# A change to a kernel

A Trainium2 kernel in raw Bass. Each change is traced through the code before it is run; then its result is given, and at the end why.

## The inputs

From the reference program:

~~~python
kernel_name = 'mk_gps_d2_gnn_r8_ede1a0'
~~~

The reference program's inputs, by name, type and shape:

~~~text
x: float32 [384, 1024]
src: int32 [12288]
dst: int32 [12288]
edge_type_5: int32 [12288]
L0_gnn_edge_type_weights: float32 [4]
L0_gnn_wq: float32 [1024, 1024]
L0_gnn_bq: float32 [1024]
L0_gnn_wk: float32 [1024, 1024]
L0_gnn_bk: float32 [1024]
L0_gnn_wv: float32 [1024, 1024]
L0_gnn_bv: float32 [1024]
L0_gnn_wiq: float32 [1024, 1024]
L0_gnn_biq: float32 [1024]
L0_gnn_wik: float32 [1024, 1024]
L0_gnn_bik: float32 [1024]
L0_gnn_wiv: float32 [1024, 1024]
L0_gnn_biv: float32 [1024]
L0_gnn_wo: float32 [1024, 1024]
L0_gnn_bo: float32 [1024]
L0_mix_beta: float32 [16]
L0_mix_Wq: float32 [1024, 1024]
L0_mix_bq: float32 [1024]
L0_mix_Wk: float32 [1024, 1024]
L0_mix_bk: float32 [1024]
L0_mix_Wv: float32 [1024, 1024]
L0_mix_bv: float32 [1024]
L0_mix_Wo: float32 [1024, 1024]
L0_mix_bo: float32 [1024]
L0_ffn_wqkv: float32 [24, 1024]
L0_ffn_w1: float32 [8, 704, 1024]
L0_ffn_w2: float32 [8, 1024, 352]
L1_gnn_W: float32 [1024, 1024]
L1_gnn_a: float32 [1, 2048]
L1_mix_W_Q: float32 [1024, 1024]
L1_mix_W_K: float32 [1024, 1024]
L1_mix_W_V: float32 [1024, 1024]
L1_mix_W_fc: float32 [1024, 1024]
L1_mix_gamma: float32 [1024]
L1_mix_beta: float32 [1024]
L1_ffn_centroids: float32 [8, 1024]
L1_ffn_w1: float32 [8, 1024, 512]
L1_ffn_b1: float32 [8, 512]
L1_ffn_w2: float32 [8, 512, 1024]
L1_ffn_b2: float32 [8, 1024]
L1_ffn_gamma: float32 [8, 1024]
L1_ffn_beta: float32 [8, 1024]
~~~

## The kernel

This version passes the check below. Parts that the changes do not touch are left out, as marked.

~~~python
from contextlib import ExitStack
import numpy as np
import concourse.bass as bass
from concourse import mybir
F32 = mybir.dt.float32
F16 = mybir.dt.float16
BF16 = mybir.dt.bfloat16
I32 = mybir.dt.int32
U32 = mybir.dt.uint32
ALU = mybir.AluOpType
ACT = mybir.ActivationFunctionType
AX = mybir.AxisListType
# ... lines 13 to 29 left out
SLOTS = 8
# ... lines 31 to 68 left out
PR_KV = 2 * NB
PR_NUM = PR_KV + 8
# ... lines 71 to 73 left out
class RouteSems:
    def __init__(self, sem, tag):
# ... lines 76 to 78 left out
        self.slots = sem(tag + "slots")
# ... lines 80 to 113 left out
def program(nc, x, stream, c32, c16, cols_d, edges_d, erows_d, up0_d, dn0_d, wqkv_d, cent_d,
            bo_g, bo_m, a_lr, gam_d, bet_d, b2_d,
            xs, ys, yo, keys_d, w_lo, w_hi, n_lo, n_hi, out):
    with ExitStack() as ctx:
# ... lines 118 to 121 left out
        ring = sb("ring", [P, SLOTS, 1024])
# ... lines 123 to 168 left out
        bank = [ctx.enter_context(nc.psum_tensor(f"bank{i}", [P, 512], F32)) for i in range(8)]
# ... lines 170 to 193 left out
        landed = [sem(f"landed{r}") for r in range(SLOTS)]
# ... lines 195 to 212 left out
        dstep = sem("dstep")
# ... lines 214 to 253 left out
        block_done = sem("block_done")
# ... lines 255 to 257 left out
        product_ready = sem("product_ready")
        product_taken = sem("product_taken")
# ... lines 260 to 275 left out
        S = G[:, 0:4 * NB * N].rearrange("p (u b n) -> p u b n", u=4, b=NB)
# ... lines 277 to 283 left out
        ringf = ring[:].rearrange("p r n -> p (r n)")
# ... lines 285 to 319 left out
        w1_odd = [ring[:, r, :] for r in range(SLOTS)]
# ... lines 321 to 325 left out
        def _(sp):
            for b in range(NB):
                sp.dma_start(xr[:, b, :], x[b * P:(b + 1) * P, :]).then_inc(x_in[b], 16)
            def load(r, c):
                sp.dma_start(ring[:, r, :], stream[c]).then_inc(landed[r], 16)
# ... lines 331 to 391 left out
            def load_w1(i, r):
                if i > 1:
                    sp.wait_ge(landed[r], 16 * (CH_F1 // 8 + i - 1))
                sp.dma_start(w1_of[i][r], stream[CH_F1 + 16 * i + r]).then_inc(landed[r], 16)
# ... lines 396 to 403 left out
            for r in range(SLOTS):
                next_chunk(CH_F1 // 8 - 1, r)
                if r == 3:
                    sp.wait_ge(product_taken, PR_NUM + 1)
# ... lines 408 to 415 left out
            sp.wait_ge(product_taken, PR_NUM + 8)
# ... lines 417 to 569 left out
        def _(act):
# ... lines 571 to 800 left out
            for b in range(NB):
                for half in range(2):
                    if b < NB - 1:
                        act.wait_ge(block_done, D_W + 2 * b + half + 1)
# ... lines 805 to 846 left out
        def _(pe):
# ... lines 848 to 865 left out
            def block_rows(b, slots, lhs, arrived, start, stop, half=1):
                for r in slots:
                    if b == 0:
                        pe.wait_ge(landed[r], arrived)
                    for k in range(2):
                        last = pe.matmul(bank[2 + 3 * half + b][:], lhs(2 * (r % 4) + k, b), ring[:, r, k * 512:(k + 1) * 512],
                                         start=(start and r == slots[0] and k == 0),
                                         stop=(stop and r == slots[-1] and k == 1), skip_group_check=True)
                    if b == NB - 1:
                        last.then_inc(chunk_used, 1)
                if b < NB - 1 and stop:
                    last.then_inc(block_done, 1)
            def chunk_T(r, rhs, free, arrived, to):
                pe.wait_ge(landed[r], arrived)
                pe.wait_ge(t_evicted, free)
                for k in range(KB):
                    last = pe.matmul(bank[to][:, 0:N], ring[:, r, k * P:(k + 1) * P], rhs(k),
                                     start=(k == 0), stop=(k == KB - 1))
                last.then_inc(chunk_used, 1)
            def chunk_N(r, lhs, k0, half, arrived, start, stop, before=None):
                pe.wait_ge(landed[r], arrived)
                for k in range(2):
                    for b in range(NB):
                        if before:
                            before(k, b)
                        last = pe.matmul(bank[2 + 3 * half + b][:], lhs(k0 + k, b),
                                         ring[:, r, k * 512:(k + 1) * 512],
                                         start=(start and k == 0), stop=(stop and k == 1), skip_group_check=True)
# ... lines 894 to 900 left out
            def tok(area):
                v = YT(area)
                return lambda k, b: v[:, k, b * P:(b + 1) * P]
# ... lines 904 to 965 left out
            def apply(p):
# ... lines 967 to 970 left out
                for mb in range(NB):
                    pe.wait_ge(pt_taken, 6 * p + 3 + mb + 1)
                    for a in range(2):
                        h = 2 * p + a
                        last = pe.matmul(bank[7][a * DH:(a + 1) * DH, 0:N], YN(3)[:, mb, h * DH:(h + 1) * DH],
                                         PT[:, 2 * (p % 2) + a, mb, :], start=(mb == 0), stop=(mb == NB - 1),
                                         skip_group_check=True)
# ... lines 978 to 980 left out
            for kk in range(4):
                chunk_N(kk, tok(5), 2 * kk, 0, 16 * (CH_B // 8 + 3), kk == 0, kk == 3)
            pe.wait_ge(t_evicted, T_O)
            scores(0)
            for kk in range(4):
                chunk_N(4 + kk, tok(5), 2 * kk, 1, 16 * (CH_B // 8 + 3), kk == 0, kk == 3)
# ... lines 987 to 1002 left out
            for kk in range(4):
                chunk_N(kk, tok(2), 2 * kk, 0, 16 * (CH_O // 8 + 1), kk == 0, False)
            pe.wait_ge(av_taken, HP)
            for kk in range(4):
                chunk_N(4 + kk, tok(4), 2 * kk, 0, 16 * (CH_O // 8 + 1), False, kk == 3)
# ... lines 1008 to 1024 left out
            block_rows(0, range(0, 4), tok(2), arrived, True, False)
            block_rows(0, gnn_slots, tok(4), arrived, False, True)
            for b in range(1, NB):
                block_rows(b, range(0, 2), tok(2), arrived, True, False)
# ... lines 1029 to 1032 left out
                block_rows(b, range(2, 4), tok(2), arrived, False, False)
                for half in range(2):
                    raw_logits(b - 1, half)
                block_rows(b, gnn_slots, tok(4), arrived, False, True)
# ... lines 1037 to 1051 left out
            def list_rows(R, turns, of, spare):
                keep_busy(3, spare)
                for e in range(turns):
                    if e:
                        keep_busy(1, spare)
                    pe.wait_ge(R.slots, e + 1 if turns == NE else min(e, 1) + 1)
# ... lines 1058 to 1168 left out
                            if kind == 0:
                                down(S, v, kind, G, dnb_over, lambda j: None, False)
                            else:
                                down1(S, v, G)
            def down1(S, v, W):
                pe.wait_ge(S.ht_done, v + 1)
                for kk in range(2):
                    for half in range(2):
                        r = 4 + 2 * kk + half
                        for k in range(2):
                            last = pe.matmul(bank[5 + half][:], hT[:, 2 * kk + k, :],
                                             W[:, r * 1024 + k * 512:r * 1024 + (k + 1) * 512],
                                             start=(kk == 0 and k == 0), stop=(kk == 1 and k == 1),
                                             skip_group_check=True)
                        last.then_inc(S.dn_used, 1)
            for b in range(NB):
                for half in range(2):
                    o = slice(half * 512, (half + 1) * 512)
                    if b == 0:
                        if half:
                            pe.wait_ge(M0.y_done, NE)
                        pe.matmul(last_sums[3 * half][:], late_T[:, 3 * P:4 * P], Yb[:, o], start=True, stop=False)
                        pe.wait_ge(M0.y_done, NE + half)
                    pe.matmul(last_sums[3 * half + b][:], late_T[:, b * P:(b + 1) * P], Xg[:, o], start=(b > 0),
                              stop=True).then_inc(spread_done, 1)
            pe_overflow(R0, O0, 0, 0, ROUNDS)
            def arr(g):
                return lambda r: 16 * (CH_L1 // 8 + g + 1)
            turn_block(T_LN3, 2 * NB, 0)
            for b in range(NB):
                pe.wait_ge(t_evicted, T_LN3 + 2 * b + 2)
                for half in range(2):
                    block_rows(b, range(4 * half, 4 * half + 4), xtok, arr(0)(half), True, True, half)
                    if b == 0:
                        turn_block(T_LN3, 2 * NB, half + 1)
            layer_N(0, xtok, arr(1), lambda half: pe.wait_ge(hkv_done, 2 * NB - 1 + half))
            pe.wait_ge(pe_input, DIAG)
            for b in range(NB):
                last = pe.matmul(bank[0][:, b * P:(b + 1) * P], ones, dg[:, b, :], start=True, stop=True)
            last.then_inc(pe_output, 1)
            layer_N(0, xtok, arr(2), lambda half: pe.wait_ge(hkv_done, N_K + 3 * half + 3))
            pe.wait_ge(pe_input, CETS)
            for b in range(NB):
                for db in range(NB):
                    pe.matmul(bank[1][:, b:b + 1], CET[:, db, b * P:(b + 1) * P], ones[:, 0:1],
                              start=(db == 0), stop=(db == NB - 1))
            h = YN(0)
            for half in range(2):
                pe.wait_ge(hkv_done, N_V + 3 * half + 3)
                for b in range(NB):
                    for db in range(NB):
                        last = pe.matmul(bank[2 + 3 * half + b][:], CET[:, db, b * P:(b + 1) * P],
                                         h[:, db, half * 512:(half + 1) * 512], start=(db == 0), stop=(db == NB - 1))
                    last.then_inc(product_ready, 1)
            K = YN(2)
            for a in range(8):
                if a == 0:
                    pe.wait_ge(product_taken, 1)
                if a >= 2:
                    pe.wait_ge(product_taken, PR_KV + a - 1)
                for b in range(NB):
                    last = pe.matmul(bank[a % 2][:, 0:130], K[:, b, a * P:(a + 1) * P], V1[:, b, a, :],
                                     start=(b == 0), stop=(b == NB - 1))
                last.then_inc(product_ready, 1)
            def attend(a):
                pe.wait_ge(t_evicted, T_Q + a + 1)
                if a < 2:
                    pe.wait_ge(product_taken, PR_KV)
                else:
                    pe.wait_ge(product_taken, PR_NUM + a - 1)
                lower, upper = slice(0, DH), slice(DH, P)
                for to, what, own, other in ((4 + 2 * (a % 2), kvbd, lower, lower), (4 + 2 * (a % 2), kvbd, upper, upper),
                                             (5 + 2 * (a % 2), ksbd, lower, upper), (5 + 2 * (a % 2), ksbd, upper, lower)):
                    last = pe.matmul(bank[to][other, 0:N], what[own, a, other], YT(1)[own, a, :], start=True, stop=True,
                                     skip_group_check=True)
                last.then_inc(product_ready, 1)
            for m in range(KB):
                if m == 0:
                    pe.wait_ge(product_taken, PR_NUM)
                chunk_T(m, lambda k: xnT[:, k, :], T_Q + m - 1, arr(3)(m), m % 2)
# ... lines 1249 to 1271 stand in the diff
                for k in range(4):
                    last = pe.transpose(bank[half][:, k * P:(k + 1) * P],
                                        xr[:, b, (4 * half + k) * P:(4 * half + k + 1) * P], ident)
                last.then_inc(tp_ready, 1)
            def affinities(b, half):
                pe.wait_ge(t_evicted, T_FE + 2 * b + half + 1)
                to = bank[2][:, b * NE:(b + 1) * NE] if b < NB - 1 else bank[5][:, 0:NE]
                for k in range(4 * half, 4 * half + 4):
                    last = pe.matmul(to, xtok(k, b), cent[:, k, :], start=(k == 0), stop=(k == KB - 1))
                if half and b:
                    last.then_inc(pe_output, 1)
            pe.wait_ge(zf_done, 2)
            pe.matmul(bank[5][:, NE:2 * NE], ones, cent_sums, start=True, stop=True).then_inc(pe_output, 1)
            for half in range(2):
                turn_features(half, 0)
            fc_block(2, 0)
            for half in range(2):
                affinities(0, half)
            fc_block(2, 1)
            for half in range(2):
                turn_features(half, 1)
            for half in range(2):
                affinities(1, half)
            keep_busy(6, 3)
            for half in range(2):
                turn_features(half, 2)
            for half in range(2):
                affinities(2, half)
            keep_busy(10, 7)
            rank_rows(R1)
            keep_busy(8, 7)
            def pair_slots(b, i):
                return hslot[:, b, 2 * i:2 * i + 2, :].rearrange("p e n -> p (e n)")
            def select_first_pair(half):
                for k in range(4):
                    for b in range(NB):
                        last = pe.matmul(bank[pair_banks(0)[half]][:, k * P:(k + 1) * P],
                                         YN(3)[:, b, (4 * half + k) * P:(4 * half + k + 1) * P], first_pair[:, b, :],
                                         start=(b == 0), stop=(b == NB - 1))
                last.then_inc(M1s.xt_ready, 1)
            pe.wait_ge(R1.slots, 1)
            pe.wait_ge(xh_ready, NB)
            select_first_pair(0)
            pe.wait_ge(R1.slots, 2)
            for i in range(1, PAIRS):
                for b in range(NB):
                    last = pe.matmul(bank[4][:, i:i + 1], pair_slots(b, i), token[:, b:b + 1],
                                     start=(b == 0), stop=(b == NB - 1))
            last.then_inc(R1.listed, 1)
            select_first_pair(1)
            def turn_slots():
                for n in range(DIRECT):
                    for b in range(NB):
                        last = pe.matmul(bank[5 + n][:, b * P:(b + 1) * P], pair_slots(b, PAIRS - DIRECT + n), id16,
                                         start=True, stop=True)
                    last.then_inc(turned_ready, 1)
            def turn_pair_rows(i):
                if i % 2:
                    pe.wait_ge(odd_gathered, 16 * (i // 2) + 16)
                else:
                    pe.wait_ge(M1s.gathered, 16 * (i // 2))
                if i >= 2:
                    pe.wait_ge(M1s.xt_done, i - 1)
                    pe.wait_ge(upper_done, i - 1)
                for h in range(2):
                    for k in range(4):
                        last = pe.transpose(bank[pair_banks(i)[h]][:, k * P:(k + 1) * P],
                                            Xgs[i % 2][:, (4 * h + k) * P:(4 * h + k + 1) * P], ident)
                    last.then_inc(M1s.xt_ready, 1)
            def up_pair(i):
                if i:
                    pe.wait_ge(M1s.h_ready, i)
                for j in range(4):
                    if j == 0:
                        pe.wait_ge(M1s.xt_done, i + 1)
                    if j == 2:
                        pe.wait_ge(upper_done, i + 1)
                    if i == 0 and j == 3:
                        turn_pair_rows(1)
                    if i:
                        for r in (j, 4 + j):
                            pe.wait_ge(landed[r], 16 * (CH_F1 // 8 + i))
                    elif j == 0:
                        pe.wait_ge(dn_in, 32 * (NE - 1) + 16 * SLOTS)
                    for k in range(2):
                        for a in range(2):
                            last = pe.matmul(bank[2][a * HC:(a + 1) * HC, :],
                                             XgT[i % 2][:, 2 * j + k, a * HC:(a + 1) * HC], w1_of[i][4 * a + j][:, k * 512:(k + 1) * 512],
                                             start=(j == 0 and k == 0), stop=(j == 3 and k == 1),
                                             skip_group_check=True)
                    last.then_inc(M1s.up_used, 1)
            def down_pair(i):
# ... lines 1364 to 1368 left out
                for kk in range(2):
                    for half in range(2):
                        j = 2 * kk + half
                        pe.wait_ge(quarter_in[j], 16 * NE + 32 * i + 32)
                        for k in range(2):
                            for a in range(2):
                                last = pe.matmul(bank[5 + half][a * HC:(a + 1) * HC, :],
# ... lines 1376 to 1378 left out
                                                 skip_group_check=True)
# ... lines 1380 to 1389 left out
            def spread(n, half, b, Yp):
                o = half * 512
                last = pe.matmul(sums[3 * half + b][:], spread_T[n][:, b * P:(b + 1) * P], Yp[:, o:o + 512],
                                 start=(n == 0), stop=(n == DIRECT - 1), skip_group_check=True)
# ... lines 1394 to 1407 left out
        def _(v):
# ... lines 1409 to 1645 left out
            for b in range(NB):
                if b < NB - 1:
                    v.wait_ge(block_done, b + 1)
# ... lines 1649 to 1676 left out
            def route(R, cap):
                v.wait_ge(R.ranked, 1)
                step(stt(posm, bank[2][:, 96:120], 1.0, small(168, 24), ALU.add, ALU.mult))
                one_hot_slots(0, posm).then_inc(R.slots, 1)
# ... lines 1681 to 1684 left out
                for e in range(1, NE):
                    one_hot_slots(e, posm).then_inc(R.slots, 1)
# ... lines 1687 to 1886 left out
            for half in range(2):
                for b in range(NB):
                    v.wait_ge(product_ready, 3 * half + b + 1)
                    ts(t_[:, b, half * 512:(half + 1) * 512], bank[2 + 3 * half + b][:], rsi[:, b:b + 1], None,
                       ALU.mult).then_inc(product_taken, 1)
            v.wait_ge(product_taken, PR_KV)
            ts(Y[:, 5, :], Y[:, 4, :], 0.0, None, ALU.min).then_inc(act_input, 1)
            for a in range(8):
                v.wait_ge(product_ready, PR_KV + a + 1)
                tt(kvbd[:, a, :], bank[a % 2][:, 0:P], bd, ALU.mult)
                ts(ksbd[:, a, :], ones, bank[a % 2][:, P:P + 1], None, ALU.mult).then_inc(product_taken, 1)
# ... lines 1898 to 1903 left out
            for a in range(8):
                v.wait_ge(product_ready, PR_NUM + a + 1)
# ... lines 1906 to 1910 left out
                last.then_inc(product_taken, 1)
# ... lines 1912 to 1926 left out
            def route_pairs():
                v.wait_ge(R1.ranked, 1)
                step(stt(posm, bank[2][:, 96:120], 1.0, small(168, 24), ALU.add, ALU.mult))
                tt(first_pair.rearrange("p b (e n) -> p b e n", e=2),
                   iota[:, 1:HC + 1].unsqueeze(1).unsqueeze(1).to_broadcast([P, NB, 2, HC]),
                   b3(posm)[:, :, 0:2].unsqueeze(3).to_broadcast([P, NB, 2, HC]), ALU.is_equal).then_inc(R1.slots, 1)
                half_slots(2, NE).then_inc(R1.slots, 1)
# ... lines 1934 to 1940 left out
            for b in range(NB):
                for half in range(2):
                    if b < NB - 1:
                        v.wait_ge(block_done, D_FC + 2 * b + half + 1)
# ... lines 1945 to 2039 left out
    I = {k: np.asarray(a) for k, a in inputs.items()}
# ... lines 2041 to 2074 left out
~~~

## The check

Each version is built for the chip and then run in the instruction-level simulator with its race detector on. The run must end, and the outputs must be finite and agree with the reference within bounds. A version can fail by a data race, a semaphore race, a deadlock, NaN or inf, wrong values, a read of memory that it has not written, or a refusal by the build. The simulator fills memory that was never written with NaN and refuses most reads of bytes that still belong to an earlier tile.

## Change 1, to the kernel above

~~~diff
--- before.py
+++ after.py
@@ -1249,23 +1249,24 @@
                 if m:
                     attend(m - 1)
             attend(7)
-            def attended(k):
-                return tok(2)(k, 0)
-            def fc_first_block(half):
-                for r in range(4 * half, 4 * half + 4):
-                    pe.wait_ge(landed[r], arr(4)(r))
-                    if half == 0:
-                        pe.wait_ge(product_taken, PR_NUM + 2 * r + 2)
+            def fc_rows(b, slots):
+                for r in slots:
+                    if b == 0:
+                        pe.wait_ge(landed[r], arr(4)(r))
+                        if r < 4:
+                            pe.wait_ge(product_taken, PR_NUM + 2 * r + 2)
                     for k in range(2):
-                        last = pe.matmul(bank[2 + 3 * half][:], attended(2 * (r % 4) + k), ring[:, r, k * 512:(k + 1) * 512],
-                                         start=(r % 4 == 0 and k == 0), stop=(r % 4 == 3 and k == 1))
-                last.then_inc(block_done, 1)
+                        last = pe.matmul(bank[2 + r // 4 * 3 + b][:], tok(2)(2 * (r % 4) + k, b), ring[:, r, k * 512:(k + 1) * 512],
+                                         start=(r % 4 == 0 and k == 0), stop=(r % 4 == 3 and k == 1),
+                                         skip_group_check=True)
+                    if r % 4 == 3:
+                        last.then_inc(block_done, 1)
             def fc_block(b, half):
                 block_rows(b, range(4 * half, 4 * half + 4), tok(2), 0, True, True, half)
-            for half in range(2):
-                fc_first_block(half)
-            for half in range(2):
-                fc_block(1, half)
+            fc_rows(0, range(0, 3))
+            fc_rows(1, range(0, 2))
+            fc_rows(0, range(3, 8))
+            fc_rows(1, range(2, 8))
             def turn_features(half, b):
                 pe.wait_ge(x2_done, 2 * NB + 2 * b + half + 1)
                 pe.wait_ge(t_evicted, T_FE + 2 * b + half - 1)
~~~

### Trace

1. The diff has one hunk, in the PE stream after `attend(7)`.
   - `attended` and `fc_first_block(half)` go. They did block 0 into `bank[2]` and `bank[5]`, with waits on `landed[r]` and `product_taken` and one `block_done` per half.
   - `fc_rows(b, slots)` comes in. It touches `bank[2 + r // 4 * 3 + b]`, `ring[:, r, :]`, `tok(2)` columns of block b, `landed`, `product_taken` and `block_done`.
   - `fc_block` stays but is no longer called for block 1; the later `fc_block(2, 0)` and `fc_block(2, 1)` stay.
   - The call order becomes block 0 slots 0-2, block 1 slots 0-1, block 0 slots 3-7, block 1 slots 2-7.

2. Bank index by hand. The expression parses as `2 + (r // 4) * 3 + b`. Block 0 gives bank 2 for r=0..3 and bank 5 for r=4..7; block 1 gives bank 3 and bank 6. The old code gave `2 + 3 * half` for block 0 and, through `block_rows`, `2 + 3 * half + b` for block 1. The banks are the same, and each output is a whole [128, 512] F32 bank. The operands are also the same: `tok(2)(2 * (r % 4) + k, b)` against `ring[:, r, k * 512:(k + 1) * 512]`.

3. Accumulation flags. Bank 2 gets r=0 (k=0 start), r=1, r=2, then bank 3 gets r=0 (k=0 start) and r=1, then bank 2 gets r=3 (k=1 stop). Could the start in bank 3 clear the bits of the open sum in bank 2? The Trainium skill's PSUM page limits the clear to the 2 KiB bank holding the output, and these are two banks, so bank 2 keeps its partial sum. Bank 3 resumes at r=2 without a start, after banks 2 and 5 were worked on, and stops at r=3. Banks 5 and 6 each start at r=4, k=0 and stop at r=7, k=1. Every bank receives one start, eight matmuls and one stop. The groups left open carry `skip_group_check=True`, as other interleaved groups in this kernel do.

4. Weight arrival. Block 1 has no `landed` wait, since `if b == 0:` guards it. Its first trip reads slots 0 and 1, after block 0 waited for `landed[0]`, `landed[1]` and `landed[2]` at `arr(4)(r)`. Its last call reads slots 2 to 7, after `fc_rows(0, range(3, 8))` waited for slots 3 to 7. The waits stand on the same PE queue earlier in program order, so every slot that block 1 reads has been waited for.

5. Arrival of the attended values. `tok(2)` index 2*(r%4)+k names feature block a of YT(2), and the vector loop increments `product_taken` once per a. With NB=3, PR_KV=6 and PR_NUM=14. Block 0 waits for 16 at r=0, 18 at r=1, 20 at r=2 and 22 at r=3. Block 1 now reads k 0..3 early, when 20 is already reached, meaning a=0..5 are done; it needs only a=0..3. Its r=2 reads k=4,5 and its r=3 reads k=6,7, both after the wait for 22.
   For r >= 4 there is no wait under `if r < 4:`, but r=3 of block 0 precedes all of those. Could block 1's token columns lag those of block 0? The loop runs over a alone, with one closing increment `last.then_inc(product_taken, 1)`. The body in lines 1906 to 1910 is left out, but a single increment per a is the only signal the old code had for these columns too, and the attend output spans `0:N` for all tokens.

6. Early bank 3 write. Formerly block 1 started after `product_taken` 22; now it can start at 20, while the vector engine may still work on a=6 and a=7. Does that work touch bank 3? `attend(a)` writes banks `4 + 2 * (a % 2)` and `5 + 2 * (a % 2)`: banks 4 and 5 for a=6, banks 6 and 7 for a=7. The corresponding vector reads are therefore in banks 4 to 7.
   The previous contents of bank 3 were the CET product for half 0, b=1, read under `product_ready` 2 and released by `product_taken` 2. PE had already waited for 14 before `chunk_T`, which uses banks 0 and 1. The bank is free on every schedule in the printed code.

7. Banks 5 and 6. Writing bank 5 while a=6 is unread, or bank 6 while a=7 is unread, would be a collision. Block 0 writes bank 5 only from r=4, behind the r=3 wait for 22, which is all eight a. Block 1 writes bank 6 last of all. Both writes come after the vector reads finish.

8. `block_done` order. Consumers wait for `D_FC + 2 * b + half + 1`: offsets 1, 2, 3, 4 for (0,0), (0,1), (1,0), (1,1). The new increments sit at `r % 4 == 3`. The first two calls, slots 0-2 and 0-1, raise none. The call on slots 3-7 raises one at r=3 (block 0, half 0) and one at r=7 (block 0, half 1). The last call raises one at r=3 (block 1, half 0) and one at r=7 (block 1, half 1). Count and order match 1 to 4. The Trainium skill's TensorE page says matmuls complete in program order, so reaching offset 3 also implies bank 3's early rows are complete.

9. Consumers against later writes. After offset 1 the vector engine reads bank 2 while PE goes on in banks 5, 3 and 6; after offset 2 it reads bank 5 while PE is in 3 and 6. Bank 3 is read only after its stop. `turn_features(0, 0)` and `turn_features(1, 0)` use banks 0 and 1 under their own waits, unchanged. No reader shares a bank with a running writer.

10. Ring reuse and deadlock. `block_rows` incremented `chunk_used` only for `b == NB - 1`, so neither the old block 0 and 1 code nor `fc_rows` raises it; the eight increments of block 2 remain and the slots are not released early. The new waits are the old ones in the same relative order, after all of `attend`. The SP waits for `product_taken` 15 and 22 depend on `attend`, already issued. No cycle arises.

11. Removed names. `attended` and `fc_first_block` are not used on any printed line after the hunk; `tok`, `arr` and `fc_block` are still defined before use.

12. Weighing. The riskiest new access is block 1's early write to bank 3 with its early read of YT(2) blocks 0 to 3. It is closed by `pe.wait_ge(product_taken, PR_NUM + 2 * r + 2)` at r=2 of block 0, with bank 3 outside the attend banks. No fault is found, so the forecast is a pass.

Verdict before the run: it passes the check (chance of passing: 96 in 100).

### Result

The version passed the check. It also gave the right result on a Trainium2 chip.

## Why change 1 passed

A near version failed with a data race:

~~~text
PsumBankConflict: PSUM bank conflict (core 0): PE WRITE(bank5) and the earlier DVE READ(bank5) both use PSUM bank 5, partitions 0-31, and nothing orders them: the earlier instruction is DVE instruction #772 and engine PE is only synchronized with DVE instructions through #771.
Prior Instruction I-7536 : DVE TensorScalarPtr wait:S[product_ready]>=21 out=[dt.float32@Y_set+9216:[[18432, 128], [1, 384]]] in=[dt.float32@bank5_set:[[512, 128], [1, 384]], 0.00000001] op0=AluOpType.add reverse0=False op1=AluOpType.bypass reverse1=False apply_transpose=False is_tensor_scalar_addr=False is_scalar_tensor_tensor=False is_tensor_tensor_scan=False negate_second_output=False  update:S[dstep]++1
[cut]
~~~

From that version to this one:

~~~diff
--- before.py
+++ after.py
@@ -1250,13 +1250,12 @@
                     attend(m - 1)
             attend(7)
-            def attended(k):
-                return tok(2)(k, 0)
-            def fc_first_block():
-                for r in (0, 1, 2, 4, 5, 6, 3, 7):
-                    pe.wait_ge(landed[r], arr(4)(r))
-                    if r < 4:
-                        pe.wait_ge(product_taken, PR_NUM + 2 * r + 2)
+            def fc_rows(b, slots):
+                for r in slots:
+                    if b == 0:
+                        pe.wait_ge(landed[r], arr(4)(r))
+                        if r < 4:
+                            pe.wait_ge(product_taken, PR_NUM + 2 * r + 2)
                     for k in range(2):
-                        last = pe.matmul(bank[2 + r // 4 * 3][:], attended(2 * (r % 4) + k), ring[:, r, k * 512:(k + 1) * 512],
+                        last = pe.matmul(bank[2 + r // 4 * 3 + b][:], tok(2)(2 * (r % 4) + k, b), ring[:, r, k * 512:(k + 1) * 512],
                                          start=(r % 4 == 0 and k == 0), stop=(r % 4 == 3 and k == 1),
                                          skip_group_check=True)
@@ -1265,7 +1264,8 @@
             def fc_block(b, half):
                 block_rows(b, range(4 * half, 4 * half + 4), tok(2), 0, True, True, half)
-            fc_first_block()
-            for half in range(2):
-                fc_block(1, half)
+            fc_rows(0, range(0, 3))
+            fc_rows(1, range(0, 2))
+            fc_rows(0, range(3, 8))
+            fc_rows(1, range(2, 8))
             def turn_features(half, b):
                 pe.wait_ge(x2_done, 2 * NB + 2 * b + half + 1)
~~~

The weakest place is the first write of `bank[5]` by block 0. `attend(6)` fills banks 4 and 5, and the vector loop reads them for a=6 after `product_ready` 21 (PR_NUM 14 + 6 + 1). Here r=4 comes after r=3 in `fc_rows(0, range(3, 8))`, and r=3 passes `pe.wait_ge(product_taken, PR_NUM + 2 * r + 2)`, which is 22: all eight a are done. Bank 6, used by `attend(7)`, is written later still.

The near version took r in the order `(0, 1, 2, 4, 5, 6, 3, 7)`. It reached bank 5 at r=4 with only 20 waited for, so a=0 to 5. The message fits: the prior DVE instruction waits `S[product_ready]>=21` and reads `bank5_set`, and PE is synchronized only through #771, not #772. The printed part names no PE instruction id; the write is likely that of the first r=4 matmul.

What moved ahead of the 22 wait here is `fc_rows(1, range(0, 2))`, in `bank[3]`, outside banks 4 to 7, on columns k 0 to 3 that 20 covers.

The deciding rule, from the message and the Trainium skill's PSUM page, is that PE and DVE accesses to one bank and quadrant must be ordered.

The trace in hindsight. The forecast was right. Step 7 decided it: bank 5 is written only behind the r=3 wait for 22, and it named the very collision the near version met. Step 6 closed the new early write by showing bank 3 lies outside banks 4 to 7. Step 5 rested partly on the left-out lines 1906 to 1910, and step 9 on left-out consumer lines after the `block_done` waits; the pass in the simulator and the correct chip result settle both for this version. The near version was not run on a chip as far as printed.

To carry over. When matmuls are reordered to fill a wait on the PE queue, check for each one moved ahead of that wait which PSUM bank it writes and whether the counts already waited for cover the vector engine's last read of that bank.
